# A change to a kernel

A Trainium2 kernel in raw Bass. Each change is traced through the code before it is run; then its result is given, and at the end why.

## The inputs

From the reference program:

~~~python
kernel_name = 'mk_adj_preln_d1_adj_r2_611691'
_drawn_inputs = setup_inputs
def setup_inputs(seed: int=0):
    np.random.seed(seed)
    _w = jnp.asarray
    def _rec_inputs():
        import jax
        import jax.numpy as jnp
        _gk = jax.random.key(seed)
        x = -0.0002928 + 1 * jax.random.normal(jax.random.fold_in(_gk, 1), (8192, 256), jnp.float32)
        _w = (1.0 + jnp.arange(8192, dtype=jnp.float32)) ** (-0.5)
        _w = _w / _w.mean()
        _pij = jnp.clip(0.00195312 * _w[:, None] * _w[None, :], 0.0, 1.0)
        _a = jax.random.uniform(jax.random.fold_in(_gk, 2), (8192, 8192)) < _pij
        adj = _a.astype(jnp.int32)
        return (x, adj)
    x, adj = _rec_inputs()
    def _L0_gnn_setup():
        import jax, jax.numpy as jnp
        import numpy as np
        N = 4096
        IN_F = 256
        OUT_F = 256
        ALPHA = 0.2
        key = jax.random.key(seed)
        k1, k2, k3, k4, k5 = jax.random.split(key, 5)
        inp = jax.random.normal(k1, (N, IN_F), dtype=jnp.float32)
        adj = jax.random.randint(k2, (N, N), 0, 2, dtype=jnp.int32)
        W1 = jax.random.normal(k3, (IN_F, OUT_F), dtype=jnp.float32) * (1.0 / np.sqrt(IN_F))
        b1 = jnp.zeros((OUT_F,), dtype=jnp.float32)
        a = jax.random.normal(k4, (2 * OUT_F,), dtype=jnp.float32) * (1.0 / np.sqrt(2 * OUT_F))
        a1 = a[:OUT_F]
        a2 = a[OUT_F:]
        b2 = jnp.zeros((), dtype=jnp.float32)
        return {'inp': inp, 'adj': adj, 'W1': W1, 'b1': b1, 'a1': a1, 'a2': a2, 'b2': b2}
    _L0_gnn_all = _L0_gnn_setup()
    _L0_gnn_in = {k: v for k, v in _L0_gnn_all.items() if k in ('W1', 'b1', 'a1', 'a2', 'b2')}
    del _L0_gnn_all
    return {'x': x, 'adj': adj, 'L0_gnn_W1': _L0_gnn_in['W1'], 'L0_gnn_b1': _L0_gnn_in['b1'], 'L0_gnn_a1': _L0_gnn_in['a1'], 'L0_gnn_a2': _L0_gnn_in['a2'], 'L0_gnn_b2': _L0_gnn_in['b2']}
def setup_inputs(seed=0):
    import zlib
    import numpy as np
    out = dict(_drawn_inputs(seed))
    spreads = {'L0_gnn_b1': (0.0, 0.1)}
    factors = {'L0_gnn_a1': 28.883}
    for name, (base, spread) in spreads.items():
        noise = np.random.default_rng([zlib.crc32(name.encode()), seed]).standard_normal(out[name].shape)
        drawn = base * np.exp(spread * noise) if base else spread * noise
        out[name] = jnp.asarray(drawn.astype(out[name].dtype))
    for name, factor in factors.items():
        out[name] = (out[name] * factor).astype(out[name].dtype)
    return out
~~~

## The kernel

This version passes the check below. Parts that the changes do not touch are left out, as marked.

~~~python
from contextlib import ExitStack
import concourse.bass as bass
from concourse import mybir
F32 = mybir.dt.float32
F16 = mybir.dt.float16
F8 = mybir.dt.float8e4
I32 = mybir.dt.int32
U32 = mybir.dt.uint32
ALU = mybir.AluOpType
ACT = mybir.ActivationFunctionType
AX_X = mybir.AxisListType.X
RMAX = bass.bass_isa.ReduceOp.max
P = 128
QUADS = 4
R = P // QUADS
ALPHA = 0.2
EPS = 1e-5
PLUS, MINUS = 0, 1
HIGH, LOW = 0, 1
LOW_SCALE = 4096.0
TABLE_SHIFT = 8.0 * 0.6931471805599453
ROUND = 12582912.0
MIXED, ONE_PLUS, ONE_MINUS = 0, 1, 2
MARGIN = 2.0 ** -20
CREDIT = {"s_last": 4, "s_tlast": 4, "s_mlast": 2, "s_mfirst": 1, "s_sum": 2, "s_half": 1,
          "s_lo": 4, "s_pick": 2}
def adjacency_attention(nc, x, adj, w1, b1, a1, a2, b2, out):
    N, F = x.shape
    QN = N // QUADS
    CH = QN // R
    FD = F + 1
    FE = F + 2
    KK = F // P
    PACK = 4
    PB = QN // (R * PACK)
    TILES = N // P
    PAIRS = TILES // 2
    GX = 8
    GROUPS = CH // GX
    RING = 4
    TB = 4
    HG = 2 * TB
    x_rows = x.rearrange("(g n) f -> g n f", g=QUADS)
    adj_rows = adj.rearrange("n (q j) -> (n q) j", q=QUADS)
    ctx = ExitStack()
    with ctx:
        def sb(name, shape, dt):
            return ctx.enter_context(nc.sbuf_tensor(name, shape, dt))
        def sem(name):
            return ctx.enter_context(nc.semaphore(name))
        tables = sb("tables", [P, 2, CH, 2, FE], F16)
        h32 = tables[:, PLUS, :, :, :].rearrange("p m a f -> p m (a f)").bitcast(F32)
        early = tables[:, MINUS, :, :, :].rearrange("p m a f -> p (m a f)").bitcast(F32)
        xs = early[:, 0:2 * GX * F].rearrange("p (u k f) -> p u k f", u=2, k=GX)
        hn = early[:, 4096:4096 + RING * F].rearrange("p (k f) -> p k f", k=RING)
        hnT = early[:, 5120:5120 + RING * F].rearrange("p (k a i) -> p k a i", k=RING, a=KK)
# ... lines 57 to 63 left out
        is_hi = sorting[:, 2048:2048 + 2 * HG * TILES].rearrange("p (s k t) -> p s k t", s=2, k=HG)
        picked = sorting[:, 3072:3072 + 4 * HG * TILES].rearrange("p (s k v t) -> p s k v t", s=2, k=HG, v=2)
        spread = sorting[:, 5120:5120 + QN].rearrange("p (m c) -> p m c", c=R)
        tau = sb("tau", [P, 2, QN], F32)
        work = sb("work", [P, 6 * 1024], F32)
        workb = work[:, :].bitcast(F8)
        masks = workb[:, 0:4 * QN].rearrange("p (g w e) -> p g w e", g=QUADS, e=PACK)
        turned = workb[:, 4 * QN:12 * QN].rearrange("p (s b i e) -> p s b i e", s=2, b=PB, e=PACK)
        scaled = work[:, 0:4 * TB * F].rearrange("p (s c k f) -> p s c k f", s=2, c=2, k=TB)
        ident = work[:, 4096:4096 + P]
        pick = work[:, 4224:4224 + QUADS * P].rearrange("p (g q r) -> p g q r", g=QUADS, q=QUADS)
        quad_ones = work[:, 4736:4736 + P]
        eye32 = work[:, 4864:4864 + R]
        all_ones = work[:, 4896:4896 + P]
        lower = work[:, 5024:5024 + P]
        count = work[:, 5152:5152 + P]
        row_no = work[:, 5280:5280 + CH]
        st = sb("st", [P, 2, CH], F32)
        late = sb("late", [P, 4 * FD + 6 * F], F32)
        parts = late[:, 0:4 * FD].rearrange("p (b c f) -> p b c f", b=2, c=2)
        xt = late[:, 4 * FD:4 * FD + 2 * F].rearrange("p (b f) -> p b f", b=2)
# ... lines 85 to 129 left out
        base = sb("base", [P, 1], F32)
        jump = sb("jump", [P, 3], F32)
        ends_i = sb("ends_i", [P, 2], I32)
        psi = sb("psi", [P, 2, QUADS, TILES], F32)
        psi_now = sb("psi_now", [P, 2, QUADS], F32)
        adj_idx = sb("adj_idx", [P, QUADS, TILES], U32)
        row_idx = sb("row_idx", [P, TILES], U32)
        adj_idx_now = sb("adj_idx_now", [P, 2, QUADS], U32)
# ... lines 138 to 142 left out
        fac = sb("fac", [P, 2, CH], F32)
        fac_low = sb("fac_low", [P, 2, CH], F32)
# ... lines 145 to 147 left out
        acc = [[[ctx.enter_context(nc.psum_tensor(f"acc{b}{c}{a}", [P, 512], F32)) for a in range(2)]
                for c in range(2)] for b in range(2)]
        bank = [acc[b][c][a] for b in range(2) for c in range(2) for a in range(2)]
        ROWS, CUM, MEAN, PICK_ROW, PICK_PSI = 6, 7, 5, 4, 7
# ... lines 152 to 170 left out
        s_spread = sem("s_spread")
        s_bc = sem("s_bc")
        s_tau = sem("s_tau")
        s_onehot = sem("s_onehot")
        s_pick = sem("s_pick")
        s_slot = sem("s_slot")
        s_quads = sem("s_quads")
        s_idx = sem("s_idx")
        s_gam = sem("s_gam")
        s_gl = sem("s_gl")
        s_eb = sem("s_eb")
        s_exp = sem("s_exp")
        s_fac = sem("s_fac")
        s_scx = sem("s_scx")
        s_scy = sem("s_scy")
        s_hi = sem("s_hi")
        s_lo = sem("s_lo")
        s_adj = [sem(f"s_adj{g}") for g in range(QUADS)]
        s_first = sem("s_first")
        s_last = sem("s_last")
# ... lines 191 to 203 left out
        s_half = sem("s_half")
# ... lines 205 to 207 left out
        s_dve = sem("s_dve")
        def wait_alone(eng, semaphore, value):
            eng.wait_ge(semaphore, value)
            eng.sem_inc(s_passed, 1)
        def list_ends(eng):
            eng.wait_ge(s_lists, 1)
            return [eng.value_load(ends_i[0:1, k:k + 1], min_val=0, max_val=TILES) for k in range(2)]
        def by_kind(eng, T, lists, make):
            with eng.If(T < lists[0]):
                make(ONE_PLUS)
            with eng.Else():
                with eng.If(T < lists[1]):
                    make(ONE_MINUS)
                with eng.Else():
                    make(MIXED)
        block = ctx.enter_context(nc.Block())
        @block.sync
        def _(sp):
            for k in range(GX):
                sp.dma_start(xs[:, 0, k, :], x_rows[:, k * R:(k + 1) * R, :]).then_inc(s_x[0][k], 16)
            sp.dma_start(w1_sb[:, :, 0:F], w1.rearrange("(a k) f -> k a f", a=KK)).then_inc(s_const, 16)
            sp.dma_start(a_bc[:, 0, :], a1.rearrange("(o f) -> o f", o=1).broadcast_to((P, F))).then_inc(s_const, 16)
            sp.dma_start(a_bc[:, 1, :], a2.rearrange("(o f) -> o f", o=1).broadcast_to((P, F))).then_inc(s_const, 16)
            sp.dma_start(b_bc[:, 0:F], b1.rearrange("(o f) -> o f", o=1).broadcast_to((P, F))).then_inc(s_const, 16)
            sp.dma_start(b2_bc[:, :], b2.rearrange("(o f) -> o f", o=1).broadcast_to((P, 1))).then_inc(s_const, 16)
            def load_group(u, half_, m0, after):
                for k in range(GX):
                    if after is not None:
                        sp.wait_ge(s_norm, after + k)
                    sp.dma_start(xs[:, half_, k, :], x_rows[:, bass.ds(m0 + k * R, R), :]).then_inc(s_x[half_][k], 16)
            load_group(1, 1, GX * R, None)
            with sp.Fori(1, GROUPS // 2) as v:
                for o in range(2):
                    load_group(None, o, v * (2 * GX * R) + o * GX * R, v * (2 * GX) + ((o - 2) * GX + 1))
        @block.gpsimd
        def _(pool):
            step = [0]
            def done(ins):
                step[0] += 1
                ins.then_inc(s_eye, 1)
                pool.wait_ge(s_eye, step[0])
# ... lines 249 to 266 left out
            done(nc.gpsimd.memset(hsum, 0.0))
            pool.wait_ge(s_h, 1)
            nc.gpsimd.tensor_tensor(hsum, hsum, h32[:, 0, 0:F], ALU.add).then_inc(s_hs, 1)
            with pool.Fori(1, CH) as m:
                pool.wait_ge(s_h, m + 1)
                pool.wait_ge(s_hs, m)
                nc.gpsimd.tensor_tensor(hsum, hsum, h32[:, m, 0:F], ALU.add).then_inc(s_hs, 1)
            pool.wait_ge(s_ends, 1)
            nc.gpsimd.partition_all_reduce(span[:, :], ends[:, :], P, RMAX).then_inc(s_span, 1)
            pool.wait_ge(s_fac, 1)
            with pool.Fori(0, CH // HG) as v:
                for o in range(2):
                    pool.wait_ge(s_lo, v * 4 + (2 * o - 2 + CREDIT["s_lo"]))
                    nc.gpsimd.tensor_tensor(
                        scaled[:, o, MINUS, :, :], h32[:, bass.ds(v * HG + o * TB, TB), 0:F],
                        fac_low[:, MINUS, bass.ds(v * HG + o * TB, TB)].rearrange("p (k i) -> p k i", i=1)
                        .broadcast_to((P, TB, F)), ALU.mult).then_inc(s_scy, 1)
            pool.wait_ge(s_idx, 1)
            def set_out(T, b, x_too, out_too, G):
                if not isinstance(G, int) or G > 1:
                    wait_alone(pool, s_xt[b], G * 16 - 16)
                if not isinstance(G, int) or G + b > 2:
                    wait_alone(pool, s_out[1 - b], G * 16 + (b * 16 - 32))
                last = nc.gpsimd.tensor_copy(adj_idx_now[:, b, :], adj_idx[:, :, bass.ds(T, 1)].rearrange("p g o -> p (g o)"))
                last.then_inc(s_ic, 1)
                if x_too:
                    nc.gpsimd.tensor_copy(x_idx_now[:, b:b + 1], row_idx[:, bass.ds(T - 2, 1)]).then_inc(s_ic, 1)
                else:
                    pool.sem_inc(s_ic, 1)
                if out_too:
                    nc.gpsimd.tensor_copy(out_idx_now[:, 1 - b:2 - b], row_idx[:, bass.ds(T - 3, 1)]).then_inc(s_ic, 1)
                else:
                    pool.sem_inc(s_ic, 1)
                wait_alone(pool, s_ic, T * 3 + 3)
# ... lines 301 to 306 left out
            def load_x(b):
                nc.gpsimd.indirect_dma_start(xt[:, b, :], None, x,
                                             bass.IndirectOffsetOnAxis(ap=x_idx_now[:, b:b + 1], axis=0))\
                  .then_inc(s_xt[b], 16)
            def store(S, b):
                wait_alone(pool, s_ot, S + 1)
                nc.gpsimd.indirect_dma_start(out, bass.IndirectOffsetOnAxis(ap=out_idx_now[:, b:b + 1], axis=0),
                                             ot[:, b, :], None)\
                  .then_inc(s_out[b], 16)
            def pair(G, with_x, with_out):
                for b in range(2):
                    T = G * 2 + b
                    set_out(T, b, with_x, with_out[b], G)
                    load_adj(T, b)
                    if with_x:
                        load_x(b)
                    if with_out[b]:
                        store(T - 3, 1 - b)
# ... lines 325 to 344 left out
        def _(act):
            act.wait_ge(s_dve, 1)
            def deviation(h):
                nc.scalar.activation(sd[:, h, :], mv[:, h, :, 1], ACT.Sqrt, bias=eps_col[:, :]).then_inc(s_sd, 1)
# ... lines 349 to 354 left out
            def group(m, h, nth, use, final):
# ... lines 356 to 367 left out
                copy_turned(m, GX - 1)
            act.wait_ge(s_var, 1)
            deviation(0)
            group(0, 0, 1, 1, False)
# ... lines 372 to 376 left out
            group(CH - GX, 1, GROUPS, GROUPS // 2, True)
            act.wait_ge(s_eb, 1)
            nc.scalar.activation(fac[:, PLUS, :], st[:, 1, :], ACT.Exp, bias=ebias[:, 0:1])
            nc.scalar.activation(fac[:, MINUS, :], st[:, 1, :], ACT.Exp, bias=ebias[:, 1:2], scale=ALPHA).then_inc(s_exp, 1)
            act.wait_ge(s_bc, 1)
            for q in range(QN // 512):
                nc.scalar.activation(tau[:, PLUS, 512 * q:512 * q + 512], bank[q][:, :], ACT.Copy)
                last = nc.scalar.activation(tau[:, MINUS, 512 * q:512 * q + 512], bank[q][:, :], ACT.Identity, scale=-1.0,
                                            bias=all_ones[:, 0:1])
            last.then_inc(s_tau, 1)
            act.wait_ge(s_fac, 1)
            with act.Fori(0, CH // HG) as v:
                for o in range(2):
                    act.wait_ge(s_lo, v * 4 + (2 * o - 2 + CREDIT["s_lo"]))
                    for k in range(TB):
                        last = nc.scalar.activation(scaled[:, o, PLUS, k, :], h32[:, v * HG + (o * TB + k), 0:F], ACT.Copy,
                                                    scale=fac_low[:, PLUS, bass.ds(v * HG + (o * TB + k), 1)])
                    last.then_inc(s_scx, 1)
                    act.wait_ge(s_scy, v * 2 + (o + 1))
                    nc.scalar.activation(tables[:, MINUS, bass.ds(v * HG + o * TB, TB), HIGH, 0:F], scaled[:, o, MINUS, :, :],
                                         ACT.Copy, scale=1.0 / LOW_SCALE).then_inc(s_hi, 1)
                    act.wait_ge(s_scx, v * 2 + (o + 1))
                    nc.scalar.activation(tables[:, PLUS, bass.ds(v * HG + o * TB, TB), HIGH, 0:F], scaled[:, o, PLUS, :, :],
                                         ACT.Copy, scale=1.0 / LOW_SCALE).then_inc(s_hi, 1)
            act.wait_ge(s_lo, 2 * (CH // TB) + CREDIT["s_lo"])
            for c in range(2):
                last = nc.scalar.activation(tables[:, c, :, HIGH, F], fac[:, c, :], ACT.Copy)
            last.then_inc(s_hi, 1)
            act.wait_ge(s_slot, 2)
            nc.scalar.activation(gamma[:, :], z[:, :], ACT.Exp, scale=-(1.0 - ALPHA)).then_inc(s_gam, 1)
            lists = list_ends(act)
            act.wait_ge(s_gam, 1)
            def tile(T, b, what):
                act.wait_ge(s_mlast, T + (1 + CREDIT["s_mlast"]))
                act.wait_ge(s_sum, T + (CREDIT["s_sum"] - 1))
                first = nc.scalar.activation(parts[:, b, 0, :], acc[b][0][HIGH][:, 0:FD], ACT.Copy)
                if what == MIXED:
                    nc.scalar.activation(parts[:, b, 1, :], acc[b][1][HIGH][:, 0:FD], ACT.Copy,
                                         scale=gamma[:, bass.ds(T, 1)]).then_inc(s_copy, 1)
                else:
                    first.then_inc(s_copy, 1)
                act.wait_ge(s_num, T + 1)
                act.wait_ge(s_half, T + CREDIT["s_half"])
                nc.scalar.activation(ex, parts[:, b, 0, 0:F], ACT.Exp, scale=rden[:, :])
                nc.scalar.activation(pos, parts[:, b, 0, 0:F], ACT.Relu, scale=rden[:, :]).then_inc(s_elu, 1)
            with act.Fori(0, PAIRS) as G:
                for b in range(2):
                    by_kind(act, G * 2 + b, lists, lambda what: tile(G * 2 + b, b, what))
        @block.vector
        def _(dve):
            chain = [0]
            def link(ins):
                chain[0] += 1
                ins.then_inc(s_dve, 1)
                dve.wait_ge(s_dve, chain[0])
            for name, semaphore in (("s_last", s_last), ("s_tlast", s_tlast), ("s_sum", s_sum),
                                    ("s_half", s_half), ("s_lo", s_lo)):
                dve.sem_inc(semaphore, CREDIT[name])
            link(nc.vector.memset(eps_col[:, :], EPS))
            link(nc.vector.memset(zero[:, :], 0.0))
            def statistics(h, use, n0):
                for k in range(GX):
                    dve.wait_ge(s_x[h][k], use * 16)
                    nc.vector.bn_stats(stats[:, h, k, :], xs[:, h, k, :]).then_inc(s_dve, 1)
                wait_alone(dve, s_dve, n0 + GX)
                for k in range(GX):
                    last = nc.vector.bn_aggr(mv[:, h, k, :], stats[:, h, k, :])
                    last.then_inc(s_var if k == GX - 1 else s_dve, 1)
            def scale_and_shift(h, nth, n0):
                dve.wait_ge(s_sd, nth)
                nc.vector.reciprocal(rstd[:, h, :], sd[:, h, :]).then_inc(s_dve, 1)
                dve.wait_ge(s_dve, n0 + 2 * GX)
                nc.vector.scalar_tensor_tensor(out=shift[:, h, :], in0=mv[:, h, :, 0], scalar=-1.0, in1=rstd[:, h, :],
                                               op0=ALU.mult, op1=ALU.mult).then_inc(s_rs, 1)
            def store_h(m, k):
                dve.wait_ge(s_hp, m + (k + 1))
                nc.vector.tensor_tensor(h32[:, m + k, 0:FE], bank[RING + k % RING][:, 0:FE], b_bc, ALU.add).then_inc(s_h, 1)
# ... lines 454 to 497 left out
            def threshold(dst, src, tmp):
                link(nc.vector.tensor_scalar(dst, src, span[:, 0:1], k2[:, :], ALU.add, ALU.mult))
                link(nc.vector.tensor_scalar(tmp, dst, -0.125, 0.625, ALU.max, ALU.min))
                link(nc.vector.tensor_scalar(dst, tmp, 1.25, -1.0, ALU.add, ALU.add))
# ... lines 502 to 547 left out
                                                op0=ALU.mult, op1=ALU.add))
            dve.wait_ge(s_mean, 1)
            link(nc.vector.tensor_scalar(hmean[:, :], bank[MEAN][:, 0:F], 1.0 / N, None, ALU.mult))
            E0 = chain[0]
            def rows_to_slots(v, o, j):
                m0 = v * (2 * HG) + o * HG
                wait_alone(dve, s_pick, j + (CREDIT["s_pick"] - 1))
                nc.vector.tensor_tensor(
                    is_lo[:, o, :, :], slot[:, 3, bass.ds(m0, HG)].rearrange("p (k i) -> p k i", i=1).broadcast_to((P, HG, P)),
                    count.rearrange("p (k i) -> p k i", k=1).broadcast_to((P, HG, P)), ALU.is_equal)
                nc.vector.tensor_tensor(
                    is_hi[:, o, :, :], slot[:, 2, bass.ds(m0, HG)].rearrange("p (k i) -> p k i", i=1).broadcast_to((P, HG, TILES)),
                    count[:, 0:TILES].rearrange("p (k i) -> p k i", k=1).broadcast_to((P, HG, TILES)), ALU.is_equal)\
                  .then_inc(s_dve, 1)
                dve.wait_ge(s_dve, j + (E0 + 1))
                nc.vector.tensor_tensor(
                    picked[:, o, :, 0, :], is_hi[:, o, :, :],
                    row_no[:, bass.ds(m0, HG)].rearrange("p (k i) -> p k i", i=1).broadcast_to((P, HG, TILES)), ALU.mult)
                nc.vector.tensor_tensor(
                    picked[:, o, :, 1, :], is_hi[:, o, :, :],
                    st[:, 0, bass.ds(m0, HG)].rearrange("p (k i) -> p k i", i=1).broadcast_to((P, HG, TILES)), ALU.mult)\
                  .then_inc(s_onehot, 1)
            def table_low(m0, o, j):
                for c, order in ((MINUS, 1), (PLUS, 2)):
                    dve.wait_ge(s_hi, j * 2 + order)
                    nc.vector.scalar_tensor_tensor(out=tables[:, c, bass.ds(m0, TB), LOW, 0:F],
                                                   in0=tables[:, c, bass.ds(m0, TB), HIGH, 0:F], scalar=-LOW_SCALE,
                                                   in1=scaled[:, o, c, :, :], op0=ALU.mult, op1=ALU.add).then_inc(s_lo, 1)
            with dve.Fori(0, CH // (2 * HG)) as v:
                for o in range(2):
                    rows_to_slots(v, o, v * 2 + o)
                    for p in range(2):
                        table_low(v * (2 * HG) + (o * HG + p * TB), p, v * 4 + (2 * o + p))
            chain[0] = E0 + CH // HG
            dve.wait_ge(s_pick, CH // HG + CREDIT["s_pick"])
            nc.vector.tensor_copy(row_s[:, :, :], bank[ROWS][:, 0:2 * TILES].rearrange("p (v t) -> p v t", v=2))\
              .then_inc(s_slot, 1)
# ... lines 585 to 587 left out
            nc.vector.tensor_scalar(adj_idx[:, :, :], bank[PICK_ROW][:, 0:QUADS * TILES].rearrange("p (g t) -> p g t", g=QUADS),
                                    float(QUADS), quad[:, :], ALU.mult, ALU.add).then_inc(s_idx, 1)
            threshold(row_psi[:, :], row_s[:, 1, :], tmp_t[:, :])
            nc.vector.tensor_scalar(z[:, :], row_s[:, 1, :], span[:, 0:1], 0.0, ALU.add, ALU.max).then_inc(s_slot, 1)
            dve.wait_ge(s_quads, 2)
            psi_q = bank[PICK_PSI][:, 0:QUADS * TILES].rearrange("p (g t) -> p g t", g=QUADS)
            link(nc.vector.tensor_scalar(psi[:, PLUS, :, :], psi_q, 1.0, None, ALU.mult))
            link(nc.vector.tensor_scalar(psi[:, MINUS, :, :], psi_q, -1.0, 1.0, ALU.mult, ALU.add))
            dve.wait_ge(s_hi, 2 * (CH // TB) + 1)
            for c in range(2):
                last = nc.vector.scalar_tensor_tensor(out=tables[:, c, :, LOW, F], in0=tables[:, c, :, HIGH, F],
                                                      scalar=-LOW_SCALE, in1=fac_low[:, c, :], op0=ALU.mult, op1=ALU.add)
            last.then_inc(s_lo, 1)
            dve.wait_ge(s_gam, 1)
            nc.vector.tensor_scalar(gamma_low[:, :], gamma[:, :], 1.0 / LOW_SCALE, None, ALU.mult).then_inc(s_gl, 1)
            dve.wait_ge(s_gl, 1)
            lists = list_ends(dve)
            dve.wait_ge(s_tau, 1)
            def make_masks(T, g, what, c):
# ... lines 607 to 611 left out
                else:
                    wait_alone(dve, s_tfirst, T * 4 + (g + 1))
                if what == MIXED:
                    nc.vector.scalar_tensor_tensor(out=dst, in0=src, scalar=psi_now[:, c, g:g + 1],
                                                   in1=tau[:, c, :].rearrange("p (e w) -> p e w", e=PACK), op0=ALU.min,
                                                   op1=ALU.is_gt if c == PLUS else ALU.is_ge, saturate=False)\
                      .then_inc(s_first if c == PLUS else s_last, 1)
                else:
                    nc.vector.tensor_scalar(dst, src, 0, None, ALU.is_gt, saturate=False).then_inc(s_last, 1)
            def turn(T, b, g, what, c):
                early_class = what == MIXED and c == PLUS
                if g == 0:
                    if early_class:
                        with dve.If(lists[1] < T):
                            wait_alone(dve, s_mfirst, T + CREDIT["s_mfirst"])
                        with dve.Else():
                            wait_alone(dve, s_mlast, T + CREDIT["s_mlast"])
                    elif what == MIXED:
                        dve.wait_ge(s_mlast, T + CREDIT["s_mlast"])
                    else:
                        dve.wait_ge(s_mlast, T + (CREDIT["s_mlast"] - 1))
                if early_class:
                    dve.wait_ge(s_first, T * 4 + (g + 1))
                else:
                    dve.wait_ge(s_last, T * 4 + (g + 1 + CREDIT["s_last"]))
                where = c if what == MIXED else b
                nc.vector.transpose(
                    turned[:, where, :, R * g:R * g + R, :].rearrange("p b r e -> p b (r e)").bitcast(U32),
                    masks[:, g, :, :].rearrange("p (b c) e -> p b (c e)", b=PB).bitcast(U32))\
                  .then_inc(s_tfirst if early_class else s_tlast, 1)
# ... lines 642 to 674 left out
            def tile(T, b, nth, what):
                first = isinstance(nth, int) and nth == 0
                def sum_before():
                    if not first and what == MIXED:
                        with dve.If(T < lists[1] + 2):
                            tile_sum(T - 2, b, ONE_PLUS)
                        with dve.Else():
                            tile_sum(T - 2, b, MIXED)
                    elif not first:
                        tile_sum(T - 2, b, what)
                c = PLUS if what == ONE_PLUS else MINUS
                if what == MIXED:
                    dve.wait_ge(s_last, T * 4 + CREDIT["s_last"])
                    nc.vector.tensor_copy(psi_now[:, :, :], psi[:, :, :, bass.ds(T, 1)].rearrange("p c g o -> p c (g o)"))\
                      .then_inc(s_psi, 1)
                    dve.wait_ge(s_psi, T + 1)
                    for g in range(QUADS):
                        make_masks(T, g, what, PLUS)
                        if g:
                            turn(T, b, g - 1, what, PLUS)
                    sum_before()
                    turn(T, b, QUADS - 1, what, PLUS)
                else:
                    dve.sem_inc(s_psi, 1)
                    dve.sem_inc(s_first, QUADS)
                    dve.sem_inc(s_tfirst, QUADS)
                make_masks(T, 0, what, c)
                make_masks(T, 1, what, c)
                turn(T, b, 0, what, c)
                make_masks(T, 2, what, c)
                turn(T, b, 1, what, c)
                make_masks(T, 3, what, c)
                turn(T, b, 2, what, c)
                if what != MIXED:
                    sum_before()
                turn(T, b, 3, what, c)
                if not first:
                    numerator(T - 2, b)
                    result(T - 2, b, nth)
            def pair(G):
                for b in range(2):
                    by_kind(dve, G * 2 + b, lists, lambda what: tile(G * 2 + b, b, G, what))
            pair(0)
            pair(1)
            with dve.Fori(2, PAIRS) as G:
                pair(G)
            for b in range(2):
                S = TILES - 2 + b
# ... lines 723 to 729 left out
        def _(pe):
            for name, semaphore in (("s_mlast", s_mlast), ("s_mfirst", s_mfirst), ("s_pick", s_pick)):
                pe.sem_inc(semaphore, CREDIT[name])
            pe.wait_ge(s_eye, 2)
            def turn_chunk(m, k):
# ... lines 735 to 758 left out
            pe.wait_ge(s_eye, 3 + 5 * QUADS + 3)
            pe.wait_ge(s_hs, CH)
            nc.tensor.matmul(bank[MEAN][:, 0:F], all_ones, hsum, start=True, stop=True).then_inc(s_mean, 1)
            pe.wait_ge(s_kind, 1)
            nc.tensor.matmul(bank[CUM][:, 0:3 * CH], lower, kind[:, :, :].rearrange("p k m -> p (k m)"), start=True, stop=True)
            nc.tensor.matmul(bank[CUM][:, 3 * CH:6 * CH], all_ones, kind[:, :, :].rearrange("p k m -> p (k m)"),
                             start=True, stop=True).then_inc(s_cum, 1)
            pe.wait_ge(s_spread, 1)
            for q in range(QN // 512):
                last = nc.tensor.matmul(bank[q][:, :], quad_ones,
                                        spread[:, 16 * q:16 * q + 16, :].rearrange("p m c -> p (m c)"), start=True, stop=True)
            last.then_inc(s_bc, 1)
            def take(o, j, start, stop):
                pe.wait_ge(s_onehot, j + 1)
                for k in range(HG):
                    last = nc.tensor.matmul(bank[ROWS][:, 0:2 * TILES], is_lo[:, o, k, :],
                                            picked[:, o, k, :, :].rearrange("p v t -> p (v t)"),
                                            start=start and k == 0, stop=stop and k == HG - 1)
                last.then_inc(s_pick, 1)
            for j in range(CH // HG):
                take(j % 2, j, j == 0, j == CH // HG - 1)
            for v, where in ((0, PICK_ROW), (1, PICK_PSI)):
                pe.wait_ge(s_slot, v + 1)
                for g in range(QUADS):
                    last = nc.tensor.matmul(bank[where][:, g * TILES:(g + 1) * TILES],
                                            pick[:, g, :, :].rearrange("p q r -> p (q r)"),
                                            row_s[:, 0, :] if v == 0 else row_psi[:, :], start=True, stop=True)
                last.then_inc(s_quads, 1)
            pe.wait_ge(s_lo, 2 * (CH // TB) + 1 + CREDIT["s_lo"])
            pe.wait_ge(s_gl, 1)
            pe.wait_ge(s_tau, 1)
            lists = list_ends(pe)
            def product(b, where, slot_, c, semaphore):
                for m in range(CH):
                    for a in range(2):
                        last = nc.tensor.matmul(acc[b][where][a][:, 0:FD], turned[:, slot_, m % PB, :, m // PB],
                                                tables[:, c, m, a, 0:FD], start=(m == 0), stop=(m == CH - 1))
                last.then_inc(semaphore, 1)
            def tile(T, b, what):
                pe.wait_ge(s_sum, T + (CREDIT["s_sum"] - 1))
                if what == MIXED:
                    wait_alone(pe, s_tfirst, T * 4 + 4)
                    product(b, 0, PLUS, PLUS, s_mfirst)
                    wait_alone(pe, s_tlast, T * 4 + (4 + CREDIT["s_tlast"]))
                    product(b, 1, MINUS, MINUS, s_mlast)
                else:
                    wait_alone(pe, s_tlast, T * 4 + (4 + CREDIT["s_tlast"]))
                    product(b, 0, b, PLUS if what == ONE_PLUS else MINUS, s_mlast)
                    pe.sem_inc(s_mfirst, 1)
            with pe.Fori(0, PAIRS) as G:
                for b in range(2):
                    by_kind(pe, G * 2 + b, lists, lambda what: tile(G * 2 + b, b, what))
def kernel(x, adj, L0_gnn_W1, L0_gnn_b1, L0_gnn_a1, L0_gnn_a2, L0_gnn_b2):
    import numpy as _np
    import concourse.bacc as _bacc
    from concourse import mybir as _mybir
    from concourse.bass_utils import run_bass_kernel_spmd as _run
    nc = _bacc.Bacc("TRN2", target_bir_lowering=False, num_devices=1, dynamic_dma_scratch_size=4096)
    given = {"x": x, "adj": adj, "w1": L0_gnn_W1, "b1": L0_gnn_b1, "a1": L0_gnn_a1, "a2": L0_gnn_a2, "b2": L0_gnn_b2}
    arrays, args = {}, []
    for name, value in given.items():
        a = _np.ascontiguousarray(value)
        if name == "b2":
            a = a.reshape(1)
        arrays[f"in_{name}"] = a
        args.append(nc.dram_tensor(f"in_{name}", a.shape, _mybir.dt.from_np(a.dtype), kind="ExternalInput").ap())
    out = nc.dram_tensor("out", given["x"].shape, F32, kind="ExternalOutput").ap()
    adjacency_attention(nc, *args, out)
    r = _run(nc, [arrays], core_ids=[0])
    return r.results[0]["out"]
~~~

## The check

Each version is built for the chip and then run in the instruction-level simulator with its race detector on. The run must end, and the outputs must be finite and agree with the reference within bounds. A version can fail by a data race, a semaphore race, a deadlock, NaN or inf, wrong values, a read of memory that it has not written, or a refusal by the build. The simulator fills memory that was never written with NaN and refuses most reads of bytes that still belong to an earlier tile.

## Change 1, to the kernel above

~~~diff
--- before.py
+++ after.py
@@ -23,7 +23,7 @@
 MIXED, ONE_PLUS, ONE_MINUS = 0, 1, 2
 MARGIN = 2.0 ** -20
 CREDIT = {"s_last": 4, "s_tlast": 4, "s_mlast": 2, "s_mfirst": 1, "s_sum": 2, "s_half": 1,
-          "s_lo": 4, "s_pick": 2}
+          "s_low": 3, "s_pick": 2}
 def adjacency_attention(nc, x, adj, w1, b1, a1, a2, b2, out):
     N, F = x.shape
     QN = N // QUADS
@@ -40,6 +40,8 @@
     RING = 4
     TB = 4
     HG = 2 * TB
+    STEPS = CH // TB
+    SORT = CH // HG
     x_rows = x.rearrange("(g n) f -> g n f", g=QUADS)
     adj_rows = adj.rearrange("n (q j) -> (n q) j", q=QUADS)
     ctx = ExitStack()
@@ -49,8 +51,8 @@
         def sem(name):
             return ctx.enter_context(nc.semaphore(name))
         tables = sb("tables", [P, 2, CH, 2, FE], F16)
-        h32 = tables[:, PLUS, :, :, :].rearrange("p m a f -> p m (a f)").bitcast(F32)
-        early = tables[:, MINUS, :, :, :].rearrange("p m a f -> p (m a f)").bitcast(F32)
+        h32 = tables[:, MINUS, :, :, :].rearrange("p m a f -> p m (a f)").bitcast(F32)
+        early = tables[:, PLUS, :, :, :].rearrange("p m a f -> p (m a f)").bitcast(F32)
         xs = early[:, 0:2 * GX * F].rearrange("p (u k f) -> p u k f", u=2, k=GX)
         hn = early[:, 4096:4096 + RING * F].rearrange("p (k f) -> p k f", k=RING)
         hnT = early[:, 5120:5120 + RING * F].rearrange("p (k a i) -> p k a i", k=RING, a=KK)
@@ -64,12 +66,11 @@
         is_hi = sorting[:, 2048:2048 + 2 * HG * TILES].rearrange("p (s k t) -> p s k t", s=2, k=HG)
         picked = sorting[:, 3072:3072 + 4 * HG * TILES].rearrange("p (s k v t) -> p s k v t", s=2, k=HG, v=2)
         spread = sorting[:, 5120:5120 + QN].rearrange("p (m c) -> p m c", c=R)
-        tau = sb("tau", [P, 2, QN], F32)
+        tau = sb("tau", [P, QN], F32)
         work = sb("work", [P, 6 * 1024], F32)
         workb = work[:, :].bitcast(F8)
         masks = workb[:, 0:4 * QN].rearrange("p (g w e) -> p g w e", g=QUADS, e=PACK)
         turned = workb[:, 4 * QN:12 * QN].rearrange("p (s b i e) -> p s b i e", s=2, b=PB, e=PACK)
-        scaled = work[:, 0:4 * TB * F].rearrange("p (s c k f) -> p s c k f", s=2, c=2, k=TB)
         ident = work[:, 4096:4096 + P]
         pick = work[:, 4224:4224 + QUADS * P].rearrange("p (g q r) -> p g q r", g=QUADS, q=QUADS)
         quad_ones = work[:, 4736:4736 + P]
@@ -78,6 +79,7 @@
         lower = work[:, 5024:5024 + P]
         count = work[:, 5152:5152 + P]
         row_no = work[:, 5280:5280 + CH]
+        scaled = sb("scaled", [P, 2, TB, FD], F32)
         st = sb("st", [P, 2, CH], F32)
         late = sb("late", [P, 4 * FD + 6 * F], F32)
         parts = late[:, 0:4 * FD].rearrange("p (b c f) -> p b c f", b=2, c=2)
@@ -130,8 +132,8 @@
         base = sb("base", [P, 1], F32)
         jump = sb("jump", [P, 3], F32)
         ends_i = sb("ends_i", [P, 2], I32)
-        psi = sb("psi", [P, 2, QUADS, TILES], F32)
-        psi_now = sb("psi_now", [P, 2, QUADS], F32)
+        psi = sb("psi", [P, QUADS, TILES], F32)
+        psi_now = sb("psi_now", [P, QUADS], F32)
         adj_idx = sb("adj_idx", [P, QUADS, TILES], U32)
         row_idx = sb("row_idx", [P, TILES], U32)
         adj_idx_now = sb("adj_idx_now", [P, 2, QUADS], U32)
@@ -171,7 +173,9 @@
         s_spread = sem("s_spread")
         s_bc = sem("s_bc")
         s_tau = sem("s_tau")
+        s_hot = sem("s_hot")
         s_onehot = sem("s_onehot")
+        s_hots = sem("s_hots")
         s_pick = sem("s_pick")
         s_slot = sem("s_slot")
         s_quads = sem("s_quads")
@@ -181,10 +185,10 @@
         s_eb = sem("s_eb")
         s_exp = sem("s_exp")
         s_fac = sem("s_fac")
-        s_scx = sem("s_scx")
-        s_scy = sem("s_scy")
+        s_sca = sem("s_sca")
+        s_scp = sem("s_scp")
         s_hi = sem("s_hi")
-        s_lo = sem("s_lo")
+        s_low = sem("s_low")
         s_adj = [sem(f"s_adj{g}") for g in range(QUADS)]
         s_first = sem("s_first")
         s_last = sem("s_last")
@@ -273,14 +277,27 @@
                 nc.gpsimd.tensor_tensor(hsum, hsum, h32[:, m, 0:F], ALU.add).then_inc(s_hs, 1)
             pool.wait_ge(s_ends, 1)
             nc.gpsimd.partition_all_reduce(span[:, :], ends[:, :], P, RMAX).then_inc(s_span, 1)
+            def with_s(v, o):
+                pool.wait_ge(s_hot, v * 2 + (o + 1))
+                nc.gpsimd.tensor_tensor(
+                    picked[:, o, :, 1, :], is_hi[:, o, :, :],
+                    st[:, 0, bass.ds(v * (2 * HG) + o * HG, HG)].rearrange("p (k i) -> p k i", i=1)
+                    .broadcast_to((P, HG, TILES)), ALU.mult).then_inc(s_hots, 1)
+            def scale(v):
+                m0 = v * HG + TB
+                pool.wait_ge(s_low, v * 2 + (CREDIT["s_low"] - 1))
+                nc.gpsimd.tensor_tensor(
+                    scaled[:, 1, :, 0:F], h32[:, bass.ds(m0, TB), 0:F],
+                    fac_low[:, PLUS, bass.ds(m0, TB)].rearrange("p (k i) -> p k i", i=1).broadcast_to((P, TB, F)),
+                    ALU.mult)
+                nc.gpsimd.tensor_copy(scaled[:, 1, :, F], fac_low[:, PLUS, bass.ds(m0, TB)]).then_inc(s_scp, 1)
             pool.wait_ge(s_fac, 1)
-            with pool.Fori(0, CH // HG) as v:
-                for o in range(2):
-                    pool.wait_ge(s_lo, v * 4 + (2 * o - 2 + CREDIT["s_lo"]))
-                    nc.gpsimd.tensor_tensor(
-                        scaled[:, o, MINUS, :, :], h32[:, bass.ds(v * HG + o * TB, TB), 0:F],
-                        fac_low[:, MINUS, bass.ds(v * HG + o * TB, TB)].rearrange("p (k i) -> p k i", i=1)
-                        .broadcast_to((P, TB, F)), ALU.mult).then_inc(s_scy, 1)
+            with pool.Fori(0, SORT // 2) as v:
+                with_s(v, 0)
+                scale(v)
+                with_s(v, 1)
+            with pool.Fori(SORT // 2, STEPS // 2) as v:
+                scale(v)
             pool.wait_ge(s_idx, 1)
             def set_out(T, b, x_too, out_too, G):
                 if not isinstance(G, int) or G > 1:
@@ -380,28 +397,27 @@
             nc.scalar.activation(fac[:, MINUS, :], st[:, 1, :], ACT.Exp, bias=ebias[:, 1:2], scale=ALPHA).then_inc(s_exp, 1)
             act.wait_ge(s_bc, 1)
             for q in range(QN // 512):
-                nc.scalar.activation(tau[:, PLUS, 512 * q:512 * q + 512], bank[q][:, :], ACT.Copy)
-                last = nc.scalar.activation(tau[:, MINUS, 512 * q:512 * q + 512], bank[q][:, :], ACT.Identity, scale=-1.0,
-                                            bias=all_ones[:, 0:1])
+                last = nc.scalar.activation(tau[:, 512 * q:512 * q + 512], bank[q][:, :], ACT.Copy)
             last.then_inc(s_tau, 1)
+            def scale(c, j, m0, o, nth):
+                act.wait_ge(s_low, j + (CREDIT["s_low"] - 2))
+                for k in range(TB):
+                    nc.scalar.activation(scaled[:, o, k, 0:F], h32[:, m0 + k, 0:F], ACT.Copy,
+                                         scale=fac_low[:, c, bass.ds(m0 + k, 1)])
+                nc.scalar.activation(scaled[:, o, :, F], fac_low[:, c, bass.ds(m0, TB)], ACT.Copy).then_inc(s_sca, 1)
+                act.wait_ge(s_sca, nth)
+            def high(c, m0, o):
+                nc.scalar.activation(tables[:, c, bass.ds(m0, TB), HIGH, 0:FD], scaled[:, o, :, :],
+                                     ACT.Copy, scale=1.0 / LOW_SCALE).then_inc(s_hi, 1)
+            def y_step(v, o):
+                scale(MINUS, v * 2 + (STEPS + o), v * HG + o * TB, o, v * 2 + (STEPS // 2 + o + 1))
+                high(MINUS, v * HG + o * TB, o)
             act.wait_ge(s_fac, 1)
-            with act.Fori(0, CH // HG) as v:
-                for o in range(2):
-                    act.wait_ge(s_lo, v * 4 + (2 * o - 2 + CREDIT["s_lo"]))
-                    for k in range(TB):
-                        last = nc.scalar.activation(scaled[:, o, PLUS, k, :], h32[:, v * HG + (o * TB + k), 0:F], ACT.Copy,
-                                                    scale=fac_low[:, PLUS, bass.ds(v * HG + (o * TB + k), 1)])
-                    last.then_inc(s_scx, 1)
-                    act.wait_ge(s_scy, v * 2 + (o + 1))
-                    nc.scalar.activation(tables[:, MINUS, bass.ds(v * HG + o * TB, TB), HIGH, 0:F], scaled[:, o, MINUS, :, :],
-                                         ACT.Copy, scale=1.0 / LOW_SCALE).then_inc(s_hi, 1)
-                    act.wait_ge(s_scx, v * 2 + (o + 1))
-                    nc.scalar.activation(tables[:, PLUS, bass.ds(v * HG + o * TB, TB), HIGH, 0:F], scaled[:, o, PLUS, :, :],
-                                         ACT.Copy, scale=1.0 / LOW_SCALE).then_inc(s_hi, 1)
-            act.wait_ge(s_lo, 2 * (CH // TB) + CREDIT["s_lo"])
-            for c in range(2):
-                last = nc.scalar.activation(tables[:, c, :, HIGH, F], fac[:, c, :], ACT.Copy)
-            last.then_inc(s_hi, 1)
+            with act.Fori(0, STEPS // 2) as v:
+                scale(PLUS, v * 2, v * HG, 0, v + 1)
+                high(PLUS, v * HG, 0)
+                act.wait_ge(s_scp, v + 1)
+                high(PLUS, v * HG + TB, 1)
             act.wait_ge(s_slot, 2)
             nc.scalar.activation(gamma[:, :], z[:, :], ACT.Exp, scale=-(1.0 - ALPHA)).then_inc(s_gam, 1)
             lists = list_ends(act)
@@ -419,9 +435,23 @@
                 act.wait_ge(s_half, T + CREDIT["s_half"])
                 nc.scalar.activation(ex, parts[:, b, 0, 0:F], ACT.Exp, scale=rden[:, :])
                 nc.scalar.activation(pos, parts[:, b, 0, 0:F], ACT.Relu, scale=rden[:, :]).then_inc(s_elu, 1)
-            with act.Fori(0, PAIRS) as G:
+            def pair(G):
                 for b in range(2):
                     by_kind(act, G * 2 + b, lists, lambda what: tile(G * 2 + b, b, what))
+            with act.If(lists[0] < STEPS):
+                with act.Fori(0, STEPS // 2) as v:
+                    for o in range(2):
+                        y_step(v, o)
+                with act.Fori(0, STEPS // 2) as G:
+                    pair(G)
+            with act.Else():
+                with act.Fori(0, STEPS // 2) as G:
+                    for o in range(2):
+                        y_step(G, o)
+                    for b in range(2):
+                        tile(G * 2 + b, b, ONE_PLUS)
+            with act.Fori(STEPS // 2, PAIRS) as G:
+                pair(G)
         @block.vector
         def _(dve):
             chain = [0]
@@ -430,7 +460,7 @@
                 ins.then_inc(s_dve, 1)
                 dve.wait_ge(s_dve, chain[0])
             for name, semaphore in (("s_last", s_last), ("s_tlast", s_tlast), ("s_sum", s_sum),
-                                    ("s_half", s_half), ("s_lo", s_lo)):
+                                    ("s_half", s_half), ("s_low", s_low)):
                 dve.sem_inc(semaphore, CREDIT[name])
             link(nc.vector.memset(eps_col[:, :], EPS))
             link(nc.vector.memset(zero[:, :], 0.0))
@@ -548,7 +578,6 @@
                                                 op0=ALU.mult, op1=ALU.add))
             dve.wait_ge(s_mean, 1)
             link(nc.vector.tensor_scalar(hmean[:, :], bank[MEAN][:, 0:F], 1.0 / N, None, ALU.mult))
-            E0 = chain[0]
             def rows_to_slots(v, o, j):
                 m0 = v * (2 * HG) + o * HG
                 wait_alone(dve, s_pick, j + (CREDIT["s_pick"] - 1))
@@ -558,27 +587,22 @@
                 nc.vector.tensor_tensor(
                     is_hi[:, o, :, :], slot[:, 2, bass.ds(m0, HG)].rearrange("p (k i) -> p k i", i=1).broadcast_to((P, HG, TILES)),
                     count[:, 0:TILES].rearrange("p (k i) -> p k i", k=1).broadcast_to((P, HG, TILES)), ALU.is_equal)\
-                  .then_inc(s_dve, 1)
-                dve.wait_ge(s_dve, j + (E0 + 1))
+                  .then_inc(s_hot, 1)
+                dve.wait_ge(s_hot, j + 1)
                 nc.vector.tensor_tensor(
                     picked[:, o, :, 0, :], is_hi[:, o, :, :],
-                    row_no[:, bass.ds(m0, HG)].rearrange("p (k i) -> p k i", i=1).broadcast_to((P, HG, TILES)), ALU.mult)
-                nc.vector.tensor_tensor(
-                    picked[:, o, :, 1, :], is_hi[:, o, :, :],
-                    st[:, 0, bass.ds(m0, HG)].rearrange("p (k i) -> p k i", i=1).broadcast_to((P, HG, TILES)), ALU.mult)\
+                    row_no[:, bass.ds(m0, HG)].rearrange("p (k i) -> p k i", i=1).broadcast_to((P, HG, TILES)), ALU.mult)\
                   .then_inc(s_onehot, 1)
-            def table_low(m0, o, j):
-                for c, order in ((MINUS, 1), (PLUS, 2)):
-                    dve.wait_ge(s_hi, j * 2 + order)
-                    nc.vector.scalar_tensor_tensor(out=tables[:, c, bass.ds(m0, TB), LOW, 0:F],
-                                                   in0=tables[:, c, bass.ds(m0, TB), HIGH, 0:F], scalar=-LOW_SCALE,
-                                                   in1=scaled[:, o, c, :, :], op0=ALU.mult, op1=ALU.add).then_inc(s_lo, 1)
-            with dve.Fori(0, CH // (2 * HG)) as v:
+            def table_low(c, v, o, j):
+                m0 = v * HG + o * TB
+                dve.wait_ge(s_hi, j + 1)
+                nc.vector.scalar_tensor_tensor(out=tables[:, c, bass.ds(m0, TB), LOW, 0:FD],
+                                               in0=tables[:, c, bass.ds(m0, TB), HIGH, 0:FD], scalar=-LOW_SCALE,
+                                               in1=scaled[:, o, :, :], op0=ALU.mult, op1=ALU.add).then_inc(s_low, 1)
+            with dve.Fori(0, SORT // 2) as v:
                 for o in range(2):
                     rows_to_slots(v, o, v * 2 + o)
-                    for p in range(2):
-                        table_low(v * (2 * HG) + (o * HG + p * TB), p, v * 4 + (2 * o + p))
-            chain[0] = E0 + CH // HG
+                    table_low(PLUS, v, o, v * 2 + o)
             dve.wait_ge(s_pick, CH // HG + CREDIT["s_pick"])
             nc.vector.tensor_copy(row_s[:, :, :], bank[ROWS][:, 0:2 * TILES].rearrange("p (v t) -> p v t", v=2))\
               .then_inc(s_slot, 1)
@@ -591,13 +615,10 @@
             nc.vector.tensor_scalar(z[:, :], row_s[:, 1, :], span[:, 0:1], 0.0, ALU.add, ALU.max).then_inc(s_slot, 1)
             dve.wait_ge(s_quads, 2)
             psi_q = bank[PICK_PSI][:, 0:QUADS * TILES].rearrange("p (g t) -> p g t", g=QUADS)
-            link(nc.vector.tensor_scalar(psi[:, PLUS, :, :], psi_q, 1.0, None, ALU.mult))
-            link(nc.vector.tensor_scalar(psi[:, MINUS, :, :], psi_q, -1.0, 1.0, ALU.mult, ALU.add))
-            dve.wait_ge(s_hi, 2 * (CH // TB) + 1)
-            for c in range(2):
-                last = nc.vector.scalar_tensor_tensor(out=tables[:, c, :, LOW, F], in0=tables[:, c, :, HIGH, F],
-                                                      scalar=-LOW_SCALE, in1=fac_low[:, c, :], op0=ALU.mult, op1=ALU.add)
-            last.then_inc(s_lo, 1)
+            link(nc.vector.tensor_scalar(psi[:, :, :], psi_q, 1.0, None, ALU.mult))
+            with dve.Fori(SORT // 2, STEPS // 2) as v:
+                for o in range(2):
+                    table_low(PLUS, v, o, v * 2 + o)
             dve.wait_ge(s_gam, 1)
             nc.vector.tensor_scalar(gamma_low[:, :], gamma[:, :], 1.0 / LOW_SCALE, None, ALU.mult).then_inc(s_gl, 1)
             dve.wait_ge(s_gl, 1)
@@ -612,10 +633,13 @@
                 else:
                     wait_alone(dve, s_tfirst, T * 4 + (g + 1))
                 if what == MIXED:
-                    nc.vector.scalar_tensor_tensor(out=dst, in0=src, scalar=psi_now[:, c, g:g + 1],
-                                                   in1=tau[:, c, :].rearrange("p (e w) -> p e w", e=PACK), op0=ALU.min,
-                                                   op1=ALU.is_gt if c == PLUS else ALU.is_ge, saturate=False)\
-                      .then_inc(s_first if c == PLUS else s_last, 1)
+                    if c == PLUS:
+                        nc.vector.scalar_tensor_tensor(out=dst, in0=src, scalar=psi_now[:, g:g + 1],
+                                                       in1=tau[:, :].rearrange("p (e w) -> p e w", e=PACK), op0=ALU.min,
+                                                       op1=ALU.is_gt, saturate=False).then_inc(s_first, 1)
+                    else:
+                        nc.vector.scalar_tensor_tensor(out=dst, in0=src, scalar=0.0, in1=dst, op0=ALU.is_gt,
+                                                       op1=ALU.subtract, saturate=False).then_inc(s_last, 1)
                 else:
                     nc.vector.tensor_scalar(dst, src, 0, None, ALU.is_gt, saturate=False).then_inc(s_last, 1)
             def turn(T, b, g, what, c):
@@ -685,7 +709,7 @@
                 c = PLUS if what == ONE_PLUS else MINUS
                 if what == MIXED:
                     dve.wait_ge(s_last, T * 4 + CREDIT["s_last"])
-                    nc.vector.tensor_copy(psi_now[:, :, :], psi[:, :, :, bass.ds(T, 1)].rearrange("p c g o -> p c (g o)"))\
+                    nc.vector.tensor_copy(psi_now[:, :], psi[:, :, bass.ds(T, 1)].rearrange("p g o -> p (g o)"))\
                       .then_inc(s_psi, 1)
                     dve.wait_ge(s_psi, T + 1)
                     for g in range(QUADS):
@@ -714,9 +738,27 @@
             def pair(G):
                 for b in range(2):
                     by_kind(dve, G * 2 + b, lists, lambda what: tile(G * 2 + b, b, G, what))
-            pair(0)
-            pair(1)
-            with dve.Fori(2, PAIRS) as G:
+            with dve.If(lists[0] < STEPS):
+                with dve.Fori(0, STEPS // 2) as v:
+                    for o in range(2):
+                        table_low(MINUS, v, o, v * 2 + (STEPS + o))
+                pair(0)
+                pair(1)
+                with dve.Fori(2, STEPS // 2) as G:
+                    pair(G)
+            with dve.Else():
+                for b in range(2):
+                    tile(b, b, 0, ONE_PLUS)
+                def pair_and_y(G):
+                    for b in range(2):
+                        tile(G * 2 + b, b, G, ONE_PLUS)
+                        table_low(MINUS, G - 1, b, G * 2 + (STEPS - 2 + b))
+                pair_and_y(1)
+                with dve.Fori(2, STEPS // 2) as G:
+                    pair_and_y(G)
+                for b in range(2):
+                    table_low(MINUS, STEPS // 2 - 1, b, 2 * STEPS - 2 + b)
+            with dve.Fori(STEPS // 2, PAIRS) as G:
                 pair(G)
             for b in range(2):
                 S = TILES - 2 + b
@@ -770,6 +812,7 @@
             last.then_inc(s_bc, 1)
             def take(o, j, start, stop):
                 pe.wait_ge(s_onehot, j + 1)
+                pe.wait_ge(s_hots, j + 1)
                 for k in range(HG):
                     last = nc.tensor.matmul(bank[ROWS][:, 0:2 * TILES], is_lo[:, o, k, :],
                                             picked[:, o, k, :, :].rearrange("p v t -> p (v t)"),
@@ -784,7 +827,7 @@
                                             pick[:, g, :, :].rearrange("p q r -> p (q r)"),
                                             row_s[:, 0, :] if v == 0 else row_psi[:, :], start=True, stop=True)
                 last.then_inc(s_quads, 1)
-            pe.wait_ge(s_lo, 2 * (CH // TB) + 1 + CREDIT["s_lo"])
+            pe.wait_ge(s_low, STEPS + CREDIT["s_low"])
             pe.wait_ge(s_gl, 1)
             pe.wait_ge(s_tau, 1)
             lists = list_ends(pe)
@@ -805,9 +848,20 @@
                     wait_alone(pe, s_tlast, T * 4 + (4 + CREDIT["s_tlast"]))
                     product(b, 0, b, PLUS if what == ONE_PLUS else MINUS, s_mlast)
                     pe.sem_inc(s_mfirst, 1)
-            with pe.Fori(0, PAIRS) as G:
+            def pair(G):
                 for b in range(2):
                     by_kind(pe, G * 2 + b, lists, lambda what: tile(G * 2 + b, b, what))
+            with pe.If(lists[0] < STEPS):
+                wait_alone(pe, s_low, 2 * STEPS + CREDIT["s_low"])
+                with pe.Fori(0, STEPS // 2) as G:
+                    pair(G)
+            with pe.Else():
+                with pe.Fori(0, STEPS // 2) as G:
+                    for b in range(2):
+                        tile(G * 2 + b, b, ONE_PLUS)
+            wait_alone(pe, s_low, 2 * STEPS + CREDIT["s_low"])
+            with pe.Fori(STEPS // 2, PAIRS) as G:
+                pair(G)
 def kernel(x, adj, L0_gnn_W1, L0_gnn_b1, L0_gnn_a1, L0_gnn_a2, L0_gnn_b2):
     import numpy as _np
     import concourse.bacc as _bacc
~~~

### Trace

1. The hunks in diff order (N=8192, CH=64, TB=4, HG=8, FD=257, TILES=64, PAIRS=32, so STEPS=16, SORT=8):
   - `CREDIT`: `s_lo: 4` becomes `s_low: 3`.
   - `h32` moves to the MINUS half of `tables`, `early` to the PLUS half.
   - `tau`, `psi`, `psi_now` lose the class dimension.
   - `scaled` leaves `work` and becomes its own `[P, 2, TB, FD]`, with two slots shared by both classes.
   - Semaphores `s_hot`, `s_hots`, `s_sca`, `s_scp`, `s_low` replace `s_scx`, `s_scy`, `s_lo`.
   - Pool: `with_s` makes `picked[..., 1, :]`; `scale(v)` fills slot 1 for odd PLUS steps.
   - ACT: `tau` copy only; even PLUS steps; both highs; MINUS steps later in `y_step`, interleaved with tiles or before them.
   - DVE: credit name; `rows_to_slots` uses `s_hot`; one `table_low` per step; MINUS mask by subtraction; tile loops split at pair 8.
   - PE: `take` also waits on `s_hots`; `s_low` gates before tiles and before pair 8.

2. Space. `tau` gives back 8192 bytes per partition, `psi` 1024, `psi_now` 16; `scaled` takes 2·4·257·4 = 8224. The total falls, so no space refusal follows.

3. Halves swapped. Can writing PLUS tables destroy `h32`? `h32` is now MINUS, so the PLUS phase writes only over `early`, whose x and normalisation buffers were consumed to make `h`. In the MINUS phase, row m of `tables[:, MINUS]` overlays row m of `h32` exactly (2·258 F16 equals 258 F32). `y_step` copies chunk m into `scaled`, then `act.wait_ge(s_sca, nth)` precedes `high`. The counts are 1..8 for PLUS and 9..24 for MINUS (`v*2 + (8 + o + 1)`), so each wait meets its own increment. Pool's reads of `h32` are covered by ACT's `s_scp` wait reaching 8 before any MINUS write. This place is sound.

4. One-hot sorting. DVE writes `is_lo` and `is_hi`, raising `s_hot` to j+1. Pool's `with_s` waits for `v*2 + (o + 1)`, which is j+1, and PE's `take` waits for both `s_onehot` and `s_hots` at j+1. Slot reuse: j=2 waits `s_pick >= 3`, which with credit 2 means take 0 is done, and take 0 required Pool's part. Every reader of the slot is ordered ahead of its refill. Removing `E0` and `chain[0] = E0 + CH // HG` matches the removal of the eight loop increments of `s_dve`.

5. The two slots of `scaled`. For PLUS step j the slot is j mod 2, written by ACT (even) or Pool (odd), read by ACT's `high`, then by DVE's `table_low` through `in1=scaled[:, o, :, :]`, which increments `s_low`. The initial value of `s_low` is 3, so after n completed lows it reads 3+n. Refilling for step j needs the low of step j−2 finished, which is n ≥ j−1, or `s_low` ≥ j+2. What does the code wait for?
   - ACT: `act.wait_ge(s_low, j + (CREDIT["s_low"] - 2))`, which is j+1.
   - Pool: `pool.wait_ge(s_low, v * 2 + (CREDIT["s_low"] - 1))`, which is 2v+2, with j=2v+1, again j+1.
   Both thresholds are one lower than the reuse requires.

6. By hand, ACT.
   - v=0: j=0, wait 1, passes at 3. Slot 0 is written, `high` raises `s_hi` to 1.
   - v=1: j=2, wait 3, which the credit alone supplies with n=0. ACT writes `scaled[:, 0, k, 0:256]` while `table_low` for j=0 may still be waiting or reading slot 0.
   - Middle, v=4: j=8, wait 9, n ≥ 6, so lows 0..5 are done; slot 0 was last used by j=6.
   - Last PLUS, v=7: j=14, wait 15, n ≥ 12; the low of j=12 needs n=13.
   - First MINUS, j=16: wait 17, n ≥ 14; the low of j=14 is not covered.
   Pool at v=1: j=3, wait 4, n ≥ 1, whereas low 1 requires n=2.

7. Does another edge close the gap for j=2? Between the two fills ACT executes `act.wait_ge(s_scp, 1)`. That increment comes from Pool's `scale(0)`, which waits for `s_low >= 2` (true from the credit) and stands behind `with_s(0, 0)`, which waits for `s_hot >= 1`. DVE raises `s_hot` in `rows_to_slots`, ahead of `table_low` j=0 in its stream, so this chain says nothing about the end of that low. ACT's own `s_sca` and `s_hi` are its own increments. No printed edge runs from DVE's read of slot 0 to ACT's second write. The Trainium skill's architecture overview states that engines run independently and synchronise only through semaphores, so elapsed time on Pool is no ordering. The suspicion stands: a write-after-read hazard on `scaled`. For Pool at j=3 the earlier `s_hot >= 3` wait does not cover it either: DVE raises that count in iteration v=1, behind `table_low` j=0 and j=1 in program order, but the j=1 completion is signalled only through `s_low`.

8. Step 7 is weaker for the Pool case than for ACT: DVE's queue is strict FIFO, so the s_hot signal of a later instruction probably follows that low. The ACT case at j=2 has no such path, and is the one relied on.

9. Remaining places, deadlock. In the `Else` branch ACT runs y steps 16 and 17, then tiles 0 and 1; DVE runs tiles 0 and 1, then tile 2 and low 16. ACT's step 19 waits 20, n ≥ 17, met by low 16, which follows tile 2 on DVE; tile 2 needs only ACT's tile 0. PE needs 19 (PLUS complete) for tile 0 and 35 before pair 8, and DVE's trailing lows 30 and 31 supply that before its own pair 8. No cycle appears in the printed lines. In the `If` branch all MINUS lows precede the tiles on every engine.

10. Masks and values. MINUS becomes (adj > 0) − dst, with dst holding the PLUS mask; `wait_alone(dve, s_tfirst, T * 4 + (g + 1))` holds the overwrite until quadrant g was turned. Set membership is the complement of `min(adj, psi) > tau` among neighbours, as before. Column F of both tables now comes from `fac_low` through `scaled`, written by ACT or Pool before `high` reads 0:FD. The start of `make_masks` and all of `numerator` and `result` are left out.

11. Weighing. Operands look legal, names are defined before use, and wait counts can be reached. The fault is the refill of `scaled` slot 0 by ACT at j=2, permitted by the credit alone while DVE's first `table_low` reads it; it recurs at every even step. The lack of order holds on every schedule, so a race detector should report it ahead of any value comparison, which would be affected only if the timing goes badly. The forecast is a data race on `scaled`.

Verdict before the run: it fails with a data race (chance of passing: 4 in 100).

### Result

The version failed with a data race.

~~~text
RaceCondition: Single-core race (core 0)
WRITE(scaled) without proper synchronization with prior op READ(scaled) which is DVE instruction #270, but this WRITE is only synchronized with DVE instructions through #268.
Prior Instruction I-2484 : DVE TensorScalarPtr out=[dt.float16@tables_set:R[DVE_tmp_2482][[66048, 128], [516, 4], [1, 257]]] in=[dt.float16@tables_set:R[DVE_tmp_2487][[66048, 128], [516, 4], [1, 257]], -4096, dt.float32@scaled_set:[[2056, 128], [1, 1028]]] op0=AluOpType.mult reverse0=False op1=AluOpType.add reverse1=False apply_transpose=False is_tensor_scalar_addr=False is_scalar_tensor_tensor=True is_tensor_tensor_scan=False negate_second_output=False  update:S[s_low]++1
Current Instruction I-1169 : ACT Activation out=[dt.float32@scaled_set:[[2056, 128], [1, 256]]] in=[dt.float32@tables_set:R[Activation_tmp_1163][[33024, 128], [1, 256]], 0, dt.float32@fac_low_set:R[Activation_tmp_1167][[128, 128], [1, 1]], 0] func=ActivationFunctionType.Copy 
~~~

## Trying a fix

Step 5 found it. The message's WRITE of `scaled` is ACT's refill of slot 0, its READ DVE #270, a `table_low`; DVE #268 fits step 7's `s_hot` chain. Both refill thresholds need one more completed low. Changing `CREDIT` alone cannot help, since it cancels.

~~~diff
--- before.py
+++ after.py
@@ -286,5 +286,5 @@
             def scale(v):
                 m0 = v * HG + TB
-                pool.wait_ge(s_low, v * 2 + (CREDIT["s_low"] - 1))
+                pool.wait_ge(s_low, v * 2 + CREDIT["s_low"])
                 nc.gpsimd.tensor_tensor(
                     scaled[:, 1, :, 0:F], h32[:, bass.ds(m0, TB), 0:F],
@@ -401,5 +401,5 @@
             last.then_inc(s_tau, 1)
             def scale(c, j, m0, o, nth):
-                act.wait_ge(s_low, j + (CREDIT["s_low"] - 2))
+                act.wait_ge(s_low, j + (CREDIT["s_low"] - 1))
                 for k in range(TB):
                     nc.scalar.activation(scaled[:, o, k, 0:F], h32[:, m0 + k, 0:F], ACT.Copy,
~~~

Both waits become j+2, so with credit 3 at least j-1 lows are complete and low j-2 has released the slot. Steps 0 and 1 pass on the credit. The tighter waits could deadlock: in the `Else` branch y step 19 needs low 17, behind DVE tile 3, which likely needs only ACT tile 1, already issued. Step 31 needs low 29, likewise reachable. The remaining risk is a second fault, perhaps in left-out lines. Chance of passing: 87 in 100.

The patched version passed the check.

The run confirms that the two raised thresholds end the reported race and that no deadlock follows on the branch of `lists[0] < STEPS` that ran; it does not say which branch that was, and the patched version was not run on a chip. The forecast's "likely needs only ACT tile 1" guessed at left-out lines. The patch cures the fault on ACT and Pool alike. It gives up nothing but the unsafe early refill; both slots remain, and the check found no further place to mend on the branch that ran.

## Why change 1 failed

The deciding rule comes from the code: `scaled` has two slots, so a step may refill one only after the `table_low` of two steps earlier, the slot's last reader. Before the change, credit 4 and a wait for 2j+2 demanded n ≥ 2j−2, both lows of step j−2.

A chip could be harmed: the Trainium skill's overview says engines synchronise only through semaphores, and an early refill could corrupt LOW table entries. At j=9 Pool's refill is not ordered behind ACT's `high` of j=7 either, so HIGH entries could be corrupted too (not run).

The trace in hindsight. The forecast of the trace was right, by the real cause. Steps 5 to 7 decided it.

A remark was false by the detector's count: step 7's, that the `s_hot >= 3` wait does not cover Pool's refill at j=3. DVE raises that count behind the low of j=1, and the message counts synchronisation as a prefix, "through #268", so a signal from a later DVE instruction covers that low. Step 8 rightly weakened the remark, and the verdict did not rest on it. Pool's later refills lose even that help, since `with_s` ends after v=3: at j=9 the wait for 10 gives n ≥ 7, while low 7 needs n=8 (not run).

Step 11's "it recurs at every even step" reaches too far. Step 0 has no earlier reader, and the credit alone permits the refill only at j=2. In the `Else` branch ACT's tile 1 waits for `s_num` at 2 before y step 18. If the left-out `numerator` raises that count, DVE raises it in its tile 3, behind low 16, and y step 18 is ordered. The even PLUS steps from j=2 on are unordered as traced.

The pass of the patched version supports steps 4 and 10 in the simulator, including the masks and left-out `make_masks`, and step 9 for whichever branch of `lists[0] < STEPS` ran, which is not printed. It settles nothing about the chip.

To carry over. When a pre-credited semaphore is re-based because buffers are shared differently, solve credit + n ≥ threshold for n at each reuse, beginning with the first, and compare it with the count at which the slot's last reader has finished. If n falls short, the refill is safe only where another edge orders it behind that reader.
